# A change to a kernel

A Trainium2 kernel in raw Bass. Each change is traced through the code before it is run; then its result is given, and at the end why.

## The inputs

From the reference program:

~~~python
kernel_name = 'mk_seq_preln_d1_jaxref_r4_13ca23'
~~~

The reference program's inputs, by name, type and shape:

~~~text
L0_attn_x: float32 [8, 512, 256]
L0_attn_wq: float32 [256, 256]
L0_attn_wk: float32 [256, 256]
L0_attn_wv: float32 [256, 256]
L0_attn_wo: float32 [256, 256]
L0_attn_wg1: float32 [256, 128]
L0_attn_wg2: float32 [128, 256]
L0_attn_norm_w: float32 [256]
L0_ffn_centroids: float32 [8, 256]
L0_ffn_ln_g: float32 [8, 256]
L0_ffn_ln_b: float32 [8, 256]
L0_ffn_w1: float32 [8, 1024, 256]
L0_ffn_b1: float32 [8, 1024]
L0_ffn_w2: float32 [8, 256, 1024]
L0_ffn_b2: float32 [8, 256]
~~~

## The kernel

This version passes the check below. Parts that the changes do not touch are left out, as marked.

~~~python
from contextlib import ExitStack
from collections import namedtuple
import numpy as np
import concourse.bass as bass
from concourse import mybir
ALU = mybir.AluOpType
ACT = mybir.ActivationFunctionType
F32 = mybir.dt.float32
BF16 = mybir.dt.bfloat16
F32R = mybir.dt.float32r
I32 = mybir.dt.int32
U8 = mybir.dt.uint8
AX_X = mybir.AxisListType.X
P = 128
EPS = 1e-5
Step = namedtuple("Step", "half par of")
def before(s, n):
    v = s.par - n
    return Step(s.half + v // s.of, v % s.of, s.of)
def number(s):
    return s.half * s.of + s.par
def need(eng, sem, per, s, k):
    base = per * s.par + k + 1
    if not isinstance(s.half, int):
        eng.wait_ge(sem, s.half * (s.of * per) + base)
    elif s.of * per * s.half + base > 1:
        eng.wait_ge(sem, s.of * per * s.half + base)
def start_at_one(eng, sems):
    for s in sems:
        eng.sem_inc(s, 1)
def build_program(nc, x, wq, wk, wv, wo, wg1, wg2, norm_w, centroids_t, ln_g, ln_b, w1_t, b1, w2_t, b2, out):
    NSEQ, T, D = x.shape
    G1 = wg1.shape[1]
    E = b2.shape[0]
    F = w1_t.shape[1] // (E * (D // P))
    TJ = T // P
    DC = D // P
    H = D // P
    NCH = H * TJ
    FC = F // P
    N = NSEQ * T
    NT = N // P
    TILES = NT + E - 1
    TS = TILES + 1
    LEVELS = 7
    HALF = P // 2
    QSCALE = (2.0 * P) ** -0.5
    RW = 2 * D + 1
    SKIP = 2 * N
    SLOTS = 4
    PAIRS = NCH // 2
    LAST = (TILES - 1) // SLOTS
    assert D == 2 * P and T == 4 * P and G1 == P and NSEQ % 2 == 0 and E == 8
    rows = nc.dram_tensor("routed_rows", (N, RW), F32, kind="Internal").ap()
    ctx = ExitStack()
    with ctx:
        def sb(name, shape, dt):
            return ctx.enter_context(nc.sbuf_tensor(name, shape, dt))
        def sem(name):
            return ctx.enter_context(nc.semaphore(name))
        w1_sb = sb("w1_sb", [P, E * DC * F], F32)
        PHASE1_AB = 24576
        ARENA = 33808
# ... lines 64 to 66 left out
            def __init__(self, at, end):
                self.at, self.end = at, end
            def take(self, n):
                self.at += n
                assert self.at <= self.end, (self.at, self.end)
                return arena[:, self.at - n:self.at]
            def take_rounded(self, name, n):
                self.take(n)
                return nc.alloc_sbuf_tensor_at(name, [P, n], F32R, offset=arena_at + 4 * (self.at - n))[:, :]
# ... lines 76 to 103 left out
        mask_f = xn2[:, 0:LEVELS * 2 * HALF]
# ... lines 105 to 115 left out
        WIDE = NT * E
# ... lines 117 to 141 left out
        masks = sb("masks", [P, LEVELS * NCH * HALF], U8)
# ... lines 143 to 148 left out
        cent_sb = sb("cent_sb", [P, DC * E], F32)
# ... lines 150 to 168 left out
        bank_a = [ctx.enter_context(nc.psum_tensor(f"bank_a{i}", [P, 512], F32)) for i in range(2)]
        bank_l = [ctx.enter_context(nc.psum_tensor(f"bank_l{i}", [P, 512], F32)) for i in range(2)]
        bank_b = [ctx.enter_context(nc.psum_tensor(f"bank_b{i}", [P, 512], F32)) for i in range(2)]
        bank_c = [ctx.enter_context(nc.psum_tensor(f"bank_c{i}", [P, 512], F32)) for i in range(2)]
# ... lines 173 to 176 left out
        s_wvg = sem("wvg_loaded")
        s_wo_in = sem("wo_loaded")
        s_small = sem("small_loaded")
# ... lines 180 to 185 left out
        s_wo = sem("wo_scaled")
# ... lines 187 to 229 left out
        s_xn2t = sem("xn2t_ready")
# ... lines 231 to 257 left out
        s_mask = sem("mask_made")
        def tiles(buf, w=D):
            return buf.rearrange("p (j d) -> p j d", d=w)
        def tree(buf, l):
            n = H * T
            at = 0 if l == 0 else 2 * n - (2 * n >> l)
            return buf[:, at:at + (n >> l)]
        def halves(ap, l):
            return ap.rearrange("p (n two h) -> p n two h", two=2, h=2 ** l)
        def factor(buf, h, l, second):
            n = P >> (l + 1)
            return strided(tree(buf, l), h * TJ * 2 * n + 1 - second, [2 * n, TJ], [2, n], [0, 2 ** l])
        def strided(base, at, *dims):
            return bass.AP(base.tensor, base.offset + at, [list(base.ap[0]), *[list(d) for d in dims]])
        K_EVEN, Q_EVEN, Q_ODD, K_ODD = 0, P, 2 * P, 3 * P
        PAIR = 4 * P
        def keys(buf, h=None):
            n = PAIRS if h is None else PAIRS // H
            return strided(buf, 0 if h is None else h * n * PAIR, [PAIR, n], [K_ODD - K_EVEN, 2], [1, P])
        def queries(buf):
            return strided(buf, Q_EVEN, [PAIR, PAIRS], [1, 2 * P])
        def chunk(buf, h, c, which):
            at = (h * TJ // 2 + c // 2) * PAIR + which[c % 2]
            return buf[:, at:at + P]
        KEY, QUERY = (K_EVEN, K_ODD), (Q_EVEN, Q_ODD)
        def level_queries(buf, m, l):
            h = 2 ** l
            return strided(buf, m * PAIR + Q_EVEN + h, [Q_ODD - Q_EVEN - h, 2], [2 * h, P // (2 * h)], [1, h])
        def updated(buf, h, l, second):
            w = 2 ** l
            return strided(buf, h * TJ * 2 * P + second * (P + w), [2 * P, TJ], [2 * w, P // (2 * w)], [1, w])
        def mixed_from(buf, h, l, odd):
            w = 2 ** l
            return strided(buf, h * TJ * 2 * P + odd * (K_ODD + w), [PAIR, PAIRS // H], [2 * w, P // (2 * w)], [1, w])
        def mixed_to(buf, h, l, odd):
            w = 2 ** l
            return strided(buf, h * (PAIRS // H) * P + odd * w, [P, PAIRS // H], [2 * w, P // (2 * w)], [1, w])
        def picked(buf, l, odd):
            h = 2 ** l
            return strided(buf, P if odd else h, [2 * P, PAIRS], [2 * h, P // (2 * h)], [1, h])
        def split_chunks(ap):
            return ap.rearrange("p (m two s) -> p m two s", two=2, s=P)
        def packed(ap, l):
            return ap.rearrange("p (n h) -> p n h", h=2 ** l)
        x_t = x.rearrange("b (j p) d -> b p j d", p=P)
        rows_t = rows.rearrange("(b j p) r -> b p j r", p=P, j=TJ)
        def seq_rows(ap, s):
            if isinstance(s.half, int):
                return ap[number(s)]
            return ap[bass.ds(number(s), 1)].squeeze(0)
        def need_apart(eng, sem, per, s, k):
            need(eng, sem, per, s, k)
            eng.sem_inc(s_held, 1)
        def column(buf, t):
            if isinstance(t.half, int):
                return buf[:, number(t):number(t) + 1]
            return buf[:, bass.ds(number(t), 1)]
        def aff_of(c):
            if isinstance(c.half, int):
                return aff[:, number(c) * TJ * E:(number(c) + 1) * TJ * E]
            return aff[:, bass.ds(number(c) * (TJ * E), TJ * E)]
        def expert_of(t):
            if isinstance(t.half, int):
                return tile_expert[0:1, number(t):number(t) + 1]
            return tile_expert[0:1, bass.ds(number(t), 1)]
        def ones_wide():
            return ones[:, 0:1].broadcast_to([P, WIDE])
        def low_w2(eng, t, n):
            e = eng.value_load(expert_of(t), min_val=0, max_val=E - 1)
            need(eng, s_ye, 1, before(t, 2), 1)
            need(eng, s_wh, 2, t, n + 1)
            w = FC * D // 2
            eng.tensor_tensor(w2_low[t.par % 2][:, n * w:(n + 1) * w], w2_sb[:, bass.ds(e * (FC * D) + n * w, w)],
                              w2_high[t.par % 2][:, n * w:(n + 1) * w], ALU.subtract).then_inc(s_wl[n], 1)
        block = ctx.enter_context(nc.Block())
        def pipeline(eng, step):
            def at(i):
                a = Step(i // 2, i % 2, 2)
                step(a if i < NSEQ else None, before(a, 1) if 0 < i <= NSEQ else None, before(a, 2) if i > 1 else None,
                     before(a, -1) if i + 1 < NSEQ else None)
            for i in range(2):
                at(i)
            with eng.Fori(1, NSEQ // 2 - 1) as half:
                for par in range(2):
                    a = Step(half, par, 2)
                    step(a, before(a, 1), before(a, 2), before(a, -1))
            for i in range(NSEQ - 2, NSEQ + 2):
                at(i)
        def rounds(eng, turn):
            for i in range(SLOTS):
                turn(Step(0, i, SLOTS))
            with eng.Fori(1, LAST - 1) as r:
                for i in range(SLOTS):
                    turn(Step(r, i, SLOTS))
            for i in range((LAST - 1) * SLOTS, TILES):
                turn(Step(i // SLOTS, i % SLOTS, SLOTS))
        def exists(t):
            return not isinstance(t.half, int) or number(t) < TILES
        @block.sync
        def _(sp):
# ... lines 358 to 362 left out
            def step(a, b, c, nxt):
                if nxt is not None and b is not None:
                    need_apart(sp, s_xn, TJ, b, TJ)
                    sp.dma_start(tiles(x_sb[nxt.par]), seq_rows(x_t, nxt)).then_inc(s_x[nxt.par], 16)
# ... lines 367 to 369 left out
                if c is not None:
# ... lines 371 to 373 left out
                    sp.dma_start(seq_rows(rows_t, c), tiles(row_sb, RW)).then_inc(s_row_out, 16)
                if a is None and b is not None:
                    need(sp, s_o, 2, b, 2)
                    need(sp, s_og, 2, b, 2)
# ... lines 378 to 380 left out
            pipeline(sp, step)
            need(sp, s_y, 2, Step(NSEQ // 2 - 1, 1, 2), 2)
            sp.wait_ge(s_row_out, 16 * NSEQ + 16)
            sp.dma_start(b2_sb, b2.rearrange("e f -> (e f)").partition_broadcast(P)).then_inc(s_b2, 16)
        @block.gpsimd
        def _(pool):
            start_at_one(pool, [*s_ve.values(), *s_rstd.values(), s_tree, s_qk, s_q0, s_base, s_take, s_put, s_wl[1]])
            made = 0
            def own(ins):
                nonlocal made
                made += 1
                ins.then_inc(s_setup, 1)
                pool.wait_ge(s_setup, made)
# ... lines 394 to 402 left out
            def make_masks():
                pool.memset(mask_f, 1.0).then_inc(s_setup, 1)
                for side in range(2):
                    pool.wait_ge(s_setup, made + 1 + side * 2 * LEVELS)
                    for l in range(LEVELS):
                        h = 2 ** l
                        for odd in range(2):
                            at = (2 * l + odd) * HALF
                            view = mask_f[:, at:at + HALF].rearrange("p (n h) -> p n h", h=h)
                            sign = -1 if side else 1
                            pool.affine_select(out=view, in_=view, compare_op=ALU.is_ge, fill=0.0,
                                               base=(1 + odd) * h - 1 if side else -odd * h,
                                               pattern=[[-sign * 2 * h, HALF // h], [0, h]],
                                               channel_multiplier=sign).then_inc(s_setup, 1)
                pool.wait_ge(s_setup, made + 1 + 4 * LEVELS)
                pool.sem_inc(s_mask, 1)
            def norm(n, s):
                need_apart(pool, s_mom[n], TJ, s, TJ)
                pool.tensor_scalar(var_eps[n][:, :], mom[n][:, :, 1], EPS, None, ALU.add).then_inc(s_ve[n], 1)
                need(pool, s_ve[n], 1, s, 1)
                pool.tensor_tensor(rstd[n][:, :], var_eps[n][:, :], minus_half[:, :], ALU.pow).then_inc(s_rstd[n], 1)
            def step(a, b, c, nxt):
# ... lines 425 to 427 left out
                if a is not None:
                    dec = decay[a.par]
                    need(pool, s_f0, H, a, H)
                    need(pool, s_state, 5, before(a, 2), 5)
                    for l in range(1, LEVELS + 1):
                        if l > 1:
                            need(pool, s_tree, LEVELS, a, l - 1)
                        two = tree(dec, l - 1).rearrange("p (n two) -> p n two", two=2)
                        pool.tensor_tensor(tree(dec, l), two[:, :, 0], two[:, :, 1], ALU.mult).then_inc(s_tree, 1)
# ... lines 437 to 450 left out
                if c is not None:
                    need(pool, s_zn, TJ, c, 0)
                    norm("z", c)
                    need(pool, s_xn2, TJ, c, TJ)
                    pool.wait_ge(s_row_out, number(c) * 16 + 16)
                    pool.tensor_tensor(tiles(row_sb, RW)[:, :, D:2 * D], tiles(x1), tiles(xn2), ALU.add).then_inc(s_base, 1)
            norm("x", Step(0, 0, 2))
            make_masks()
            pipeline(pool, step)
            pool.wait_ge(s_aff, NSEQ + 1)
            made += 1 + 4 * LEVELS
            own(pool.iota(iota_r, pattern=[[1, P]], base=0, channel_multiplier=0, allow_small_or_imprecise_dtypes=True))
            own(pool.affine_select(out=below, in_=ones[:, :], compare_op=ALU.is_gt, fill=0.0, base=0,
# ... lines 464 to 467 left out
            def gather(t):
                p = t.par
                need(pool, s_yo, 1, before(t, SLOTS), 1)
                pool.tensor_copy(take_now[:, p:p + 1], column(take_idx, t)).then_inc(s_take, 1)
                need_apart(pool, s_take, 1, t, 1)
                pool.indirect_dma_start(out=gathered[p], out_offset=None, in_=rows,
                                        in_offset=bass.IndirectOffsetOnAxis(ap=take_now[:, p:p + 1], axis=0)).then_inc(s_rows[p], 16)
            def scatter(t):
                p = t.par
                if not isinstance(t.half, int) or t.half > 0:
                    pool.wait_ge(s_out[p], t.half * 16)
                pool.tensor_copy(put_now[:, p:p + 1], column(put_idx, t)).then_inc(s_put, 1)
                need_apart(pool, s_put, 1, t, 1)
                need_apart(pool, s_yo, 1, t, 1)
                pool.indirect_dma_start(out=out, out_offset=bass.IndirectOffsetOnAxis(ap=put_now[:, p:p + 1], axis=0),
                                        in_=y_out[p], in_offset=None, bounds_check=N - 1, oob_is_err=False).then_inc(s_out[p], 16)
            for p in range(SLOTS):
                gather(Step(0, p, SLOTS))
            low_w2(pool, Step(0, 0, SLOTS), 1)
            def turn(t):
                if exists(before(t, -1)):
                    low_w2(pool, before(t, -1), 1)
                if exists(before(t, -SLOTS)):
                    gather(before(t, -SLOTS))
                scatter(t)
# ... lines 493 to 496 left out
        def _(act):
            start_at_one(act, [s_mix, s_xn, s_f, s_on, s_xnt, s_k, s_qs, s_g1, s_v, s_gate, s_kt, s_ont, s_xn2, s_xn2t, s_aff, s_alpha, s_zn, s_xl, s_now, s_wh, s_hr])
            act.dma_start(wg1_sb.rearrange("p (c n) -> p c n", c=DC), wg1.rearrange("(c p) n -> p c n", p=P)).then_inc(s_wvg, 16)
            act.dma_start(wv_sb.rearrange("p (c n) -> p c n", c=DC), wv.rearrange("(c p) n -> p c n", p=P)).then_inc(s_wvg, 16)
            act.dma_start(wg2_sb, wg2).then_inc(s_wvg, 16)
            act.dma_start(wo_sb.rearrange("p (c n) -> p c n", c=DC), wo.rearrange("(c p) n -> p c n", p=P)).then_inc(s_wo_in, 16)
            act.dma_start(norm_col[:, :], norm_w).then_inc(s_wo_in, 16)
            act.dma_start(cent_sb[:, :], centroids_t).then_inc(s_small, 16)
            act.dma_start(g_col[:, :], ln_g).then_inc(s_small, 16)
            act.dma_start(b_col[:, :], ln_b).then_inc(s_small, 16)
            act.dma_start(b1_col[:, :], b1).then_inc(s_small, 16)
            for e in range(E):
                act.dma_start(w1_sb[:, e * DC * F:(e + 1) * DC * F], w1_t[:, e * DC * F:(e + 1) * DC * F]).then_inc(s_w1, 16)
            def copy(dst, src):
                return act.activation(dst, src, ACT.Copy)
            def mix(b, l, h):
                need(act, s_lev, H * LEVELS, b, H * (l - 1) + h + 1 if l > 0 else 0)
                if l == 0:
                    need(act, s_k, H, b, h + 1)
                for odd in range(2):
                    if l > 0:
                        need(act, s_up, 2 * H * LEVELS, b, 2 * (H * (l - 1) + h) + odd + 1)
                    copy(mixed_to(k_mix[l % 2], h, l, odd), mixed_from(kq[b.par], h, l, odd)).then_inc(s_mix, 1)
            def normed(n, dst, src, s, j, done):
                act.activation(dst, tiles(src)[:, j], ACT.Identity, bias=shift[n][:, j:j + 1],
                               scale=rstd[n][:, j:j + 1]).then_inc(done, 1)
            def x_norm(a):
                need(act, s_shift["x"], 1, a, 1)
                need(act, s_tp, DC, a, 0)
                for j in range(TJ):
                    normed("x", tiles(xn)[:, j], x_sb[a.par], a, j, s_xn)
            def xn_copy(a, i):
                need(act, s_tp, DC, a, i + 1)
                if i == 0:
                    need(act, s_gz, 2, a, 0)
                copy(xn_t[:, i * T:(i + 1) * T], bank_a[i][:, :]).then_inc(s_xnt, 1)
            def k_sigmoid(a, h):
                need(act, s_kz, H, a, h + 1)
                if h == 0:
                    need(act, s_k7, 1, before(a, 2), 1)
                act.activation(keys(kq[a.par], h), split_chunks(bank_a[h][:, :]), ACT.Sigmoid).then_inc(s_k, 1)
            def one_minus_k(a, h):
                if h == 0:
                    need(act, s_up, 2 * H * LEVELS, before(a, 2), 2 * H * LEVELS)
                need(act, s_k, H, a, h + 1)
                act.activation(split_chunks(tree(decay[a.par], 0)[:, h * T:(h + 1) * T]), keys(kq[a.par], h), ACT.Copy,
                               bias=1.0, scale=-1.0).then_inc(s_f, 1)
            def q_sigmoid(a, h):
                need(act, s_qz, H, a, h + 1)
                if h == 0:
                    need(act, s_qk, 1, a, 0)
                    need(act, s_q0, 1, a, 0)
                act.activation(q_raw[:, h * T:(h + 1) * T], bank_a[h][:, :], ACT.Sigmoid).then_inc(s_qs, 1)
            def o_norm(c, j):
                need(act, s_shift["o"], 1, c, 1)
                normed("o", tiles(o_sb)[:, j], o_sb, c, j, s_on)
            def o_copy(c, i):
                need(act, s_ot, DC, c, i + 1)
                if i == 0:
                    need(act, s_y, 2, c, 0)
                copy(o_t[:, i * T:(i + 1) * T], bank_c[i][:, :]).then_inc(s_ont, 1)
            def g1_copy(a):
                need(act, s_g1z, 1, a, 1)
                copy(g1_t, bank_a[0][:, :]).then_inc(s_g1, 1)
            def k_tok_copies(b):
                need(act, s_k7, 1, b, 1)
                need(act, s_kv, 2, b, 0)
                copy(k_tok[:, 0:512], bank_b[0][:, :]).then_inc(s_kt, 1)
                copy(k_tok[:, 512:768], bank_b[1][:, 0:256]).then_inc(s_kt, 1)
            def xn2_norm(c):
                need(act, s_shift["u"], 1, c, 1)
                need(act, s_base, 1, c, 0)
                need(act, s_stat["z"], TJ, c, 0)
                need(act, s_t2, DC, c, 0)
                for j in range(TJ):
                    normed("u", tiles(xn2)[:, j], x1, c, j, s_xn2)
            def xn2_copies(c):
                need(act, s_affz, 1, c, 0)
                for i in range(DC):
                    need(act, s_t2, DC, c, i + 1)
                    copy(xn2_t[:, i * T:(i + 1) * T], bank_c[i][:, :]).then_inc(s_xn2t, 1)
            def v_copy(a, i):
                if i == 0:
                    need(act, s_o, 2, before(a, 2), 2)
                need(act, s_vz, 2, a, i + 1)
                copy(v_sb[a.par][:, i * 512:(i + 1) * 512], bank_a[1 - i][:, :]).then_inc(s_v, 1)
            def gate_sigmoid(a, i):
                if i == 0:
                    need(act, s_og, 2, before(a, 2), 2)
                need(act, s_gz, 2, a, i + 1)
                act.activation(gate[a.par][:, i * 512:(i + 1) * 512], bank_a[1 - i][:, :], ACT.Sigmoid).then_inc(s_gate, 1)
            def affinities(c):
                need(act, s_affz, 1, c, 1)
                need(act, s_best, 1, c, 1)
                copy(aff_of(c), bank_c[0][:, 0:TJ * E]).then_inc(s_aff, 1)
                act.activation(tiles(row_sb, RW)[:, :, 2 * D], aff_best[:, :], ACT.Sigmoid).then_inc(s_alpha, 1)
            def zn_norm(c):
                need(act, s_shift["z"], 1, c, 1)
                act.wait_ge(s_row_out, number(c) * 16 + 16)
                for j in range(TJ):
                    normed("z", tiles(row_sb, RW)[:, j, 0:D], xn2, c, j, s_zn)
            def step(a, b, c, nxt):
                def of(s, f, *args):
                    if s is not None:
                        f(s, *args)
# ... lines 602 to 638 left out
                of(c, affinities)
            x_norm(Step(0, 0, 2))
            pipeline(act, step)
            act.wait_ge(s_small, 64)
            act.wait_ge(s_idx, 3)
            def gains(t):
                e = act.value_load(expert_of(t), min_val=0, max_val=E - 1)
                need(act, s_zt, 1, t, 1)
                need(act, s_h, 2, before(t, 2), 2)
                for i in range(DC):
                    act.activation(xl_t[t.par % 2][:, i * P:(i + 1) * P], bank_b[0][:, i * P:(i + 1) * P], ACT.Identity,
                                   bias=b_col[:, bass.ds(e * DC + i, 1)], scale=g_col[:, bass.ds(e * DC + i, 1)]).then_inc(s_xl, 1)
            def copy_w1(t, n):
                e = act.value_load(expert_of(t), min_val=0, max_val=E - 1)
                need(act, s_h, 2, before(t, 1), n + 1)
                w = slice(n * F // 2, (n + 1) * F // 2)
                src = w1_sb[:, bass.ds(e * (DC * F), DC * F)].rearrange("p (c f) -> p c f", c=DC)
                copy(w1_now.rearrange("p (c f) -> p c f", c=DC)[:, :, w], src[:, :, w]).then_inc(s_now, 1)
            def high_w2(t, n):
                e = act.value_load(expert_of(t), min_val=0, max_val=E - 1)
                need(act, s_ye, 1, before(t, 2), 1)
                w = FC * D // 2
                copy(w2_high[t.par % 2][:, n * w:(n + 1) * w], w2_sb[:, bass.ds(e * (FC * D) + n * w, w)]).then_inc(s_wh, 1)
            def relu(t):
                need(act, s_ye, 1, t, 0)
                for i in range(2):
                    need(act, s_hb, 2, t, i + 1)
                    w = slice(i * F // 2, (i + 1) * F // 2)
                    act.activation(h_high[:, w], h_sb[:, w], ACT.Relu).then_inc(s_hr, 1)
# ... lines 668 to 682 left out
            act.wait_ge(s_row_out, 16 * NSEQ + 16)
            t0, t1 = Step(0, 0, SLOTS), Step(0, 1, SLOTS)
            for n in range(2):
                copy_w1(t0, n)
# ... lines 687 to 694 left out
        def _(pe):
            start_at_one(pe, [s_tp, s_kz, s_qz, s_g1z, s_vz, s_gz, s_dz, s_lev, s_k7, s_kv, s_o, s_ot, s_y, s_t2, s_affz, s_zt, s_h, s_ye])
            def level(b, l, h):
                buf = kq[b.par]
                if l == 0:
                    need(pe, s_q0, 1, b, 1)
                need(pe, s_mix, 2 * H * LEVELS, b, 2 * (H * l + h + 1))
                need(pe, s_pick, 2 * LEVELS, b, 2 * max(l - 1, 0))
                for m in range(h * PAIRS // H, (h + 1) * PAIRS // H):
                    bank = bank_l[l % 2][:, m * P:(m + 1) * P].rearrange("p (two n h) -> p two n h", two=2, h=2 ** l)
                    ins = pe.matmul(bank, k_mix[l % 2][:, m * P:(m + 1) * P], level_queries(buf, m, l), start=True, stop=True)
                ins.then_inc(s_lev, 1)
            def transposes(a, i):
                need(pe, s_xn, TJ, a, TJ)
                need(pe, s_at0, H, a, 0)
                for j in range(TJ):
                    m = pe.transpose(bank_a[i][:, j * P:(j + 1) * P], tiles(xn)[:, j, i * P:(i + 1) * P], ident[:, :])
                m.then_inc(s_tp, 1)
            def channels(w, width, h, bank, i):
                return pe.matmul(bank[:, :], w[:, i * width + h * P:i * width + (h + 1) * P], xn_t[:, i * T:(i + 1) * T],
                                 start=(i == 0), stop=(i == DC - 1))
            def k_proj(a, h, i):
                need(pe, s_xnt, DC, a, max(h, i) + 1)
                m = channels(wk_sb, D, h, bank_a[h], i)
                if i == DC - 1:
                    m.then_inc(s_kz, 1)
            def q_proj(a, h, i):
                need(pe, s_k, H, a, h + 1)
                m = channels(wq_sb, D, h, bank_a[h], i)
                if i == DC - 1:
                    m.then_inc(s_qz, 1)
            def g1_proj(a):
                need(pe, s_q, H, a, 1)
                for i in range(DC):
                    m = channels(wg1_sb, G1, 0, bank_a[0], i)
                m.then_inc(s_g1z, 1)
            def v_proj(a, half):
                if half == 0:
                    need(pe, s_q, H, a, 2)
                else:
                    need(pe, s_g1, 1, a, 1)
                for j in range(2):
                    for i in range(DC):
                        t0 = i * T + (2 * half + j) * P
                        m = pe.matmul(bank_a[1 - half][:, j * D:(j + 1) * D], xn_t[:, t0:t0 + P], wv_sb[:, i * D:(i + 1) * D],
                                      start=(i == 0), stop=(i == DC - 1))
                m.then_inc(s_vz, 1)
            def gate_proj(a, half):
                need(pe, s_g1, 1, a, 1)
                need(pe, s_v, 2, a, half + 1)
                for j in range(2):
                    t0 = (2 * half + j) * P
                    m = pe.matmul(bank_a[1 - half][:, j * D:(j + 1) * D], g1_t[:, t0:t0 + P], wg2_sb[:, :], start=True, stop=True)
                m.then_inc(s_gz, 1)
            def diagonal(a, h):
                need(pe, s_qk, 1, a, 1)
                need(pe, s_gate, 2, a, h + 1)
                pe.matmul(bank_a[1 - h][:, :], ones[:, :], qk[:, h * T:(h + 1) * T], start=True, stop=True).then_inc(s_dz, 1)
            def k_transposes(b):
                need(pe, s_up, 2 * H * LEVELS, b, 2 * H * LEVELS)
                need(pe, s_og, 2, b, 0)
                for c in range(TJ - 1):
                    for h in range(H):
                        n = c * H + h
                        m = pe.transpose(bank_b[n // 4][:, n % 4 * P:(n % 4 + 1) * P],
                                         chunk(kq[b.par], h, c, KEY), ident[:, :])
                m.then_inc(s_k7, 1)
            def key_values(b):
                need(pe, s_v, 2, b, 2)
                for c in range(TJ - 1):
                    for h in range(H):
                        n = c * H + h
                        if n % 4 == 0:
                            need(pe, s_kt, 2, b, n // 4 + 1)
                        if n == 4:
                            m.then_inc(s_kv, 1)
                        m = pe.matmul(bank_b[n // 4][:, n % 4 * P:(n % 4 + 1) * P], k_tok[:, n * P:(n + 1) * P],
                                      v_sb[b.par][:, n * P:(n + 1) * P], start=True, stop=True)
                m.then_inc(s_kv, 1)
            def outputs(b, half, between=None):
                need(pe, s_pick, 2 * LEVELS, b, 2 * LEVELS)
                need(pe, s_state, 5, b, 5)
                for c in (2 * half, 2 * half + 1):
# ... lines 778 to 782 left out
                            pe.matmul(dst, chunk(kq[b.par], h, c, QUERY), state[:, n * P:(n + 1) * P], start=True, stop=False)
                        m = pe.matmul(dst, attn_t[b.par][:, t0:t0 + P], v_sb[b.par][:, c * D + h * P:c * D + (h + 1) * P],
                                      start=(c == 0), stop=True)
                        if (c % 2, h) == (1, H - 1):
                            m.then_inc(s_o, 1)
                        if between is not None:
                            between(2 * (c * H + h))
                            between(2 * (c * H + h) + 1)
            def o_transposes(c, i):
                need(pe, s_on, TJ, c, TJ)
                if i == 0:
                    need(pe, s_aff, 1, c, 0)
                    need(pe, s_best, 1, c, 0)
                else:
                    need(pe, s_xn2t, DC, c, 0)
                for j in range(TJ):
                    m = pe.transpose(bank_c[i][:, j * P:(j + 1) * P], tiles(o_sb)[:, j, i * P:(i + 1) * P], ident[:, :])
                m.then_inc(s_ot, 1)
            def out_proj(c, half, j):
                need(pe, s_ont, DC, c, DC)
                for i in range(DC):
                    t0 = i * T + (2 * half + j) * P
                    m = pe.matmul(bank_c[half][:, j * D:(j + 1) * D], o_t[:, t0:t0 + P], wo_sb[:, i * D:(i + 1) * D],
                                  start=(i == 0), stop=(i == DC - 1))
                if j == 1:
                    m.then_inc(s_y, 1)
            def xn2_transposes(c):
                need(pe, s_xn2, TJ, c, TJ)
                need(pe, s_x1, 2, c, 2)
                for i in range(DC):
                    for j in range(TJ):
                        m = pe.transpose(bank_c[i][:, j * P:(j + 1) * P], tiles(xn2)[:, j, i * P:(i + 1) * P], ident[:, :])
                    m.then_inc(s_t2, 1)
            def affinity(c, n):
                j, i = n // DC, n % DC
                if n == 0:
                    need(pe, s_xn2t, DC, c, DC)
                m = pe.matmul(bank_c[0][:, j * E:(j + 1) * E], xn2_t[:, i * T + j * P:i * T + (j + 1) * P],
                              cent_sb[:, i * E:(i + 1) * E], start=(i == 0), stop=(i == DC - 1))
                if n == DC * TJ - 1:
                    m.then_inc(s_affz, 1)
            def step(a, b, c, nxt):
                def of(s, f, *args):
                    if s is not None:
                        f(s, *args)
                of(b, level, 0, 0)
                of(a, transposes, 0)
                of(a, transposes, 1)
                of(b, level, 0, 1)
                of(a, k_proj, 0, 0)
                of(b, level, 1, 0)
                of(a, k_proj, 0, 1)
                of(b, level, 1, 1)
                of(a, k_proj, 1, 0)
                of(b, level, 2, 0)
                of(a, k_proj, 1, 1)
                of(b, level, 2, 1)
                of(a, q_proj, 0, 0)
                of(b, level, 3, 0)
                of(a, q_proj, 0, 1)
                of(b, level, 3, 1)
                of(c, o_transposes, 0)
                of(c, o_transposes, 1)
                of(b, level, 4, 0)
                of(a, q_proj, 1, 0)
                of(b, level, 4, 1)
                of(c, out_proj, 0, 0)
                of(b, level, 5, 0)
                of(c, out_proj, 0, 1)
                of(b, level, 5, 1)
                of(c, out_proj, 1, 0)
                of(b, level, 6, 0)
                of(c, out_proj, 1, 1)
                of(b, level, 6, 1)
                of(a, q_proj, 1, 1)
                of(b, k_transposes)
                of(a, g1_proj)
                of(b, key_values)
                of(a, v_proj, 0)
                of(a, v_proj, 1)
                of(a, gate_proj, 0)
                if a is None:
                    of(b, outputs, 0)
                    of(b, outputs, 1)
                    of(c, xn2_transposes)
                    for n in range(DC * TJ):
                        of(c, affinity, n)
                    return
                of(c, xn2_transposes)
                of(a, gate_proj, 1)
                of(a, diagonal, 0)
                if b is not None:
                    outputs(b, 0, None if c is None else lambda n: affinity(c, n))
                of(a, diagonal, 1)
                of(b, outputs, 1)
            pe.wait_ge(s_const, 1)
            pe.wait_ge(s_wqk, 32)
            pe.wait_ge(s_wvg, 48)
            pe.wait_ge(s_wo, DC)
            pe.wait_ge(s_small, 64)
            pipeline(pe, step)
            pe.wait_ge(s_r, 5)
            pe.wait_ge(s_const, 2)
            pe.matmul(bank_a[0][:, 0:WIDE], below, onehot, start=True, stop=True)
            pe.matmul(bank_a[1][:, 0:WIDE], ones[:, :], onehot, start=True, stop=True).then_inc(s_rank, 1)
            for g in range(4):
                pe.wait_ge(s_hot, g + 4)
                for t in range(g * NT // 4, (g + 1) * NT // 4):
                    m = pe.matmul(bank_b[1][:, 0:3 * TS], lo_hot[:, t * P:(t + 1) * P], hi_hot[:, t * 3 * TS:(t + 1) * 3 * TS],
                                  start=(t == 0), stop=(t == NT - 1))
            m.then_inc(s_inv, 1)
            def z_transposes(t):
                p = t.par
                pe.wait_ge(s_rows[p], t.half * 16 + 16)
                need(pe, s_xl, DC, t, 0)
                for i in range(DC):
                    m = pe.transpose(bank_b[0][:, i * P:(i + 1) * P], gathered[p][:, i * P:(i + 1) * P], ident[:, :])
                m.then_inc(s_zt, 1)
            def up(t):
                need(pe, s_xl, DC, t, DC)
                for k in range(FC):
                    if k % 4 == 0:
                        need(pe, s_hb, 2, before(t, 1), k // 4 + 1)
                        need(pe, s_now, 2, t, k // 4 + 1)
                    for i in range(DC):
                        m = pe.matmul(bank_a[k // 4][:, k % 4 * P:(k % 4 + 1) * P], w1_now[:, i * F + k * P:i * F + (k + 1) * P],
                                      xl_t[t.par % 2][:, i * P:(i + 1) * P], start=(i == 0), stop=(i == DC - 1))
                    if k % 4 == 3:
                        m.then_inc(s_h, 1)
            def down(t):
                p = t.par % 2
                need(pe, s_yb, 1, before(t, 2), 1)
                for k in range(FC):
                    if k % 4 == 0:
                        need(pe, s_hr, 2, t, k // 4 + 1)
                        need(pe, s_hl, 2, t, k // 4 + 1)
                        need(pe, s_wh, 2, t, k // 4 + 1)
                        need(pe, s_wl[k // 4], 1, t, 1)
                    for n, (h, w) in enumerate(((h_low, w2_high), (h_high, w2_low), (h_high, w2_high))):
                        m = pe.matmul(bank_c[p][:, 0:D], h[:, k * P:(k + 1) * P], w[p][:, k * D:(k + 1) * D],
                                      start=(k == 0 and n == 0), stop=(k == FC - 1 and n == 2))
                m.then_inc(s_ye, 1)
            pe.wait_ge(s_idx, 3)
            pe.wait_ge(s_w1, 16 * E)
            z_transposes(Step(0, 0, SLOTS))
            z_transposes(Step(0, 1, SLOTS))
            up(Step(0, 0, SLOTS))
            pe.wait_ge(s_w2, 16 * E)
            def turn(t):
                if exists(before(t, -1)):
                    up(before(t, -1))
                if exists(before(t, -2)):
                    z_transposes(before(t, -2))
                down(t)
            rounds(pe, turn)
        @block.vector
        def _(dve):
            start_at_one(dve, [*s_stat.values(), *s_mom.values(), *s_shift.values(), s_f0, s_q, s_up, s_pick, s_state, s_og,
                               s_x1, s_at0, s_best, s_hb, s_wl[0], s_hl, s_yb, s_yo])
            def sums(n, src, js):
                for j in js:
                    dve.bn_stats(stat[n][:, j, :], tiles(src)[:, j]).then_inc(s_stat[n], 1)
            def moments(n, s):
                for j in range(TJ):
                    need_apart(dve, s_stat[n], TJ, s, j + 1)
                    dve.bn_aggr(mom[n][:, j, :], stat[n][:, j, :]).then_inc(s_mom[n], 1)
            def stats(n, src, s):
                sums(n, src, range(TJ))
                moments(n, s)
            def shifts(n, s):
                need(dve, s_rstd[n], 1, s, 1)
                dve.scalar_tensor_tensor(out=shift[n][:, :], in0=mom[n][:, :, 0], scalar=-1.0, in1=rstd[n][:, :],
                                         op0=ALU.mult, op1=ALU.mult).then_inc(s_shift[n], 1)
            def x_stats(a):
                dve.wait_ge(s_x[a.par], a.half * 16 + 16)
                stats("x", x_sb[a.par], a)
            def update(b, l, h):
                need(dve, s_lev, H * LEVELS, b, H * l + h + 1)
                if l > 0:
                    need(dve, s_tree, LEVELS, b, l)
                    need(dve, s_up, 2 * H * LEVELS, b, 2 * (H * (l - 1) + h + 1))
                for second in range(2):
                    half = updated(kq[b.par], h, l, second)
                    dve.tensor_tensor(half, half, factor(decay[b.par], h, l, second), ALU.mult).then_inc(s_up, 1)
            def pick(b, l):
                if l == 0:
                    need_apart(dve, s_at0, H, b, H)
                else:
                    need_apart(dve, s_pick, 2 * LEVELS, b, 2 * l)
                for odd in range(2):
                    m0 = (2 * l + odd) * PAIRS * HALF
                    mask = masks[:, m0:m0 + PAIRS * HALF].rearrange("p (m n h) -> p m n h", m=PAIRS, h=2 ** l)
                    scores = bank_l[l % 2][:, :].rearrange("p (m two s) -> p m two s", m=PAIRS, two=2)[:, :, odd, :]
                    dve.copy_predicated(picked(attn_t[b.par], l, odd), mask, scores.rearrange("p m (n h) -> p m n h", h=2 ** l)).then_inc(s_pick, 1)
            def attn_diagonal(a, h):
                need(dve, s_o, 2, before(a, 2), 2)
                need(dve, s_dz, H, a, h + 1)
                dve.tensor_tensor(attn_t[a.par][:, h * T:(h + 1) * T].rearrange("p (n t) -> p n t", t=P),
                                  bank_a[1 - h][:, :].rearrange("p (n t) -> p n t", t=P),
                                  ident[:, :].unsqueeze(1).broadcast_to([P, TJ, P]), ALU.mult).then_inc(s_at0, 1)
            def largest(c):
                need(dve, s_affz, 1, c, 1)
                need(dve, s_alpha, 1, c, 0)
                dve.tensor_reduce(aff_best[:, :], bank_c[0][:, 0:TJ * E].rearrange("p (j e) -> p j e", e=E), AX_X,
                                  ALU.max).then_inc(s_best, 1)
            def decays(a, h):
                need(dve, s_f, H, a, h + 1)
                f = tree(decay[a.par], 0)[:, h * T:(h + 1) * T]
                dve.scalar_tensor_tensor(out=f, in0=f, scalar=0.5, in1=f, op0=ALU.is_equal,
                                         op1=ALU.subtract).then_inc(s_f0, 1)
            def q_mult(a, h):
                need(dve, s_qs, H, a, h + 1)
                dve.tensor_tensor(q_raw[:, h * T:(h + 1) * T], bank_a[h][:, :], q_raw[:, h * T:(h + 1) * T],
                                  ALU.mult).then_inc(s_q, 1)
            def residual(c, half):
                need(dve, s_y, 2, c, half + 1)
                if half == 0:
                    dve.wait_ge(s_xres, number(c) * 16 + 16)
                    need(dve, s_base, 1, c, 0)
                w = slice(half * 512, half * 512 + 512)
                dve.tensor_tensor(x1[:, w], bank_c[half][:, :], x_res[:, w], ALU.add).then_inc(s_x1, 1)
            def states(b):
                need(dve, s_kv, 2, b, 1)
                f7 = tree(decay[b.par], LEVELS)
                dve.tensor_copy(state[:, 0:D], bank_b[0][:, 0:D]).then_inc(s_state, 1)
                for c in range(1, TJ - 1):
# ... lines 1009 to 1018 left out
            def gating(b, i):
                if i == 0:
                    need(dve, s_gate, 2, b, 2)
                    need(dve, s_ot, DC, b, 0)
                need(dve, s_o, 2, b, i + 1)
                w = slice(i * 512, i * 512 + 512)
                dve.scalar_tensor_tensor(out=o_sb[:, w], in0=bank_b[i][:, :], scalar=QSCALE, in1=gate[b.par][:, w],
                                         op0=ALU.mult, op1=ALU.mult).then_inc(s_og, 1)
            def step(a, b, c, nxt):
                def of(s, f, *args):
                    if s is not None:
                        f(s, *args)
                def output(b, largest_of=None, diagonal_of=None):
                    of(diagonal_of, attn_diagonal, 0)
                    of(b, gating, 0)
                    if b is not None:
                        need(dve, s_og, 2, b, 1)
                        sums("o", o_sb, (0, 1))
                    of(largest_of, largest)
                    of(diagonal_of, attn_diagonal, 1)
                    of(b, gating, 1)
                def level(l):
                    of(b, update, l, 0)
                    if l > 0:
                        of(b, pick, l - 1)
                    of(b, update, l, 1)
# ... lines 1045 to 1050 left out
                if c is not None:
                    need(dve, s_on, TJ, c, 0)
                    shifts("o", c)
                level(2)
                level(3)
                of(a, decays, 0)
                level(4)
                of(a, decays, 1)
                level(5)
                of(a, q_mult, 0)
                level(6)
                of(b, pick, 6)
                if c is not None:
                    residual(c, 0)
                    residual(c, 1)
                of(a, q_mult, 1)
                if c is not None:
                    need(dve, s_x1, 2, c, 2)
                    stats("u", x1, c)
                if a is None:
                    of(b, states)
                    if c is not None:
                        need(dve, s_xn2, TJ, c, 0)
                        shifts("u", c)
                    of(b, output)
                    if c is not None:
                        need(dve, s_xn2, TJ, c, TJ)
                        stats("z", xn2, c)
                        need(dve, s_zn, TJ, c, 0)
                        shifts("z", c)
                        largest(c)
                    return
                if c is not None:
                    need(dve, s_xn2, TJ, c, 0)
                    shifts("u", c)
                of(nxt, x_stats)
                of(b, states)
                if c is not None:
                    need(dve, s_xn2, TJ, c, TJ)
                    stats("z", xn2, c)
                if nxt is not None:
                    need(dve, s_xn, TJ, nxt, 0)
                    shifts("x", nxt)
                if c is not None:
                    need(dve, s_zn, TJ, c, 0)
                    shifts("z", c)
                output(b, c, a)
            dve.wait_ge(s_wo_in, 32)
            for i in range(DC):
                dve.tensor_scalar(wo_sb[:, i * D:(i + 1) * D], wo_sb[:, i * D:(i + 1) * D], norm_col[:, i:i + 1], None,
                                  ALU.mult).then_inc(s_wo, 1)
            x_stats(Step(0, 0, 2))
            shifts("x", Step(0, 0, 2))
            dve.wait_ge(s_mask, 1)
            dve.tensor_copy(masks[:, :].rearrange("p (l m s) -> p l m s", m=PAIRS, s=HALF),
                            mask_f.rearrange("p (l s) -> p l s", s=HALF).unsqueeze(2).broadcast_to([P, 2 * LEVELS, PAIRS, HALF])).then_inc(s_mask, 1)
            dve.wait_ge(s_mask, 2)
            pipeline(dve, step)
            done = 0
            def own(ins):
                nonlocal done
                done += 1
                ins.then_inc(s_r, 1)
                dve.wait_ge(s_r, done)
            def te(ap):
                return ap.rearrange("p (t e) -> p t e", e=E)
            def over_t(ap):
                return ap.unsqueeze(1).broadcast_to([P, NT, E])
            def over_e(ap):
                return ap.unsqueeze(2).broadcast_to([P, NT, E])
            dve.wait_ge(s_aff, NSEQ + 1)
            dve.wait_ge(s_zn, TJ * NSEQ + 1)
            dve.wait_ge(s_base, NSEQ + 1)
            own(dve.tensor_reduce(aff_max, te(aff[:, :]), AX_X, ALU.max))
            own(dve.tensor_tensor(te(is_max), te(aff[:, :]), over_e(aff_max), ALU.is_equal))
            own(dve.scalar_tensor_tensor(out=te(is_max), in0=te(is_max), scalar=-float(E), in1=over_t(iota_e[:, :]),
                                         op0=ALU.mult, op1=ALU.add))
            own(dve.tensor_reduce(first, te(is_max), AX_X, ALU.min))
            own(dve.scalar_tensor_tensor(out=te(onehot), in0=over_t(iota_e[:, :]), scalar=-float(E), in1=over_e(first),
                                         op0=ALU.add, op1=ALU.is_equal))
            dve.wait_ge(s_rank, 1)
            own(dve.tensor_copy(count_e.rearrange("p (e t) -> p t e", e=E), te(bank_a[1][:, 0:WIDE])))
            own(dve.tensor_tensor_scan(out=cum_e, data0=ones_wide(), data1=count_e, initial=0.0, op0=ALU.mult, op1=ALU.add))
            upto = small[:, 0:E]
            n_e = small[:, E:2 * E]
            prior = small[:, 2 * E:3 * E]
            n_up = small[:, 3 * E:4 * E]
            nt_e = small[:, 4 * E:5 * E]
            t_upto = small[:, 5 * E:6 * E]
            off = small[:, 6 * E:7 * E]
            own(dve.tensor_copy(upto, cum_e.rearrange("p (e t) -> p e t", e=E)[:, :, NT - 1]))
            own(dve.tensor_reduce(n_e, count_e.rearrange("p (e t) -> p e t", e=E), AX_X, ALU.add))
            own(dve.tensor_tensor(prior, upto, n_e, ALU.subtract))
            own(dve.tensor_scalar(n_up, n_e, float(P - 1), None, ALU.add))
            own(dve.tensor_copy(ntile_i[:, 0:E], n_up))
            own(dve.tensor_scalar(ntile_i[:, E:2 * E], ntile_i[:, 0:E], 7, None, ALU.arith_shift_right))
            own(dve.tensor_copy(nt_e, ntile_i[:, E:2 * E]))
            own(dve.tensor_tensor_scan(out=t_upto, data0=ones[:, 0:E], data1=nt_e, initial=0.0, op0=ALU.mult, op1=ALU.add))
            own(dve.tensor_tensor(off, t_upto, nt_e, ALU.subtract))
            own(dve.scalar_tensor_tensor(out=off, in0=off, scalar=float(P), in1=prior, op0=ALU.mult, op1=ALU.subtract))
            own(dve.tensor_tensor(cum_e, cum_e, count_e, ALU.subtract))
            own(dve.tensor_tensor(te(place), te(bank_a[0][:, 0:WIDE]), cum_e.rearrange("p (e t) -> p t e", e=E), ALU.add))
# ... lines 1153 to 1161 left out
            wide = [P, NT, TS]
            dve.tensor_tensor(hot[:, :, 0, :], iota_t[:, :].unsqueeze(1).broadcast_to(wide), hi_f.unsqueeze(2).broadcast_to(wide),
                              ALU.is_equal).then_inc(s_hot, 1)
            dve.wait_ge(s_hot, 1)
            dve.tensor_scalar(hot[:, :, 1, :], hot[:, :, 0, :], iota_p[:, 0:1], None, ALU.mult).then_inc(s_hot, 1)
            dve.tensor_tensor(hot[:, :, 2, :], hot[:, :, 0, :], iota_t[:, 0:NT].unsqueeze(2).broadcast_to(wide),
                              ALU.mult).then_inc(s_hot, 1)
            dve.wait_ge(s_const, 2)
            lo3 = lo_hot.rearrange("p (t r) -> p t r", r=P)
            for g in range(4):
                n = NT // 4
                dve.tensor_tensor(lo3[:, g * n:(g + 1) * n], iota_r.unsqueeze(1).broadcast_to([P, n, P]),
                                  lo_f[:, g * n:(g + 1) * n].unsqueeze(2).broadcast_to([P, n, P]), ALU.is_equal).then_inc(s_hot, 1)
            own(dve.tensor_tensor(ge_f[:, 0:TS * (E - 1)].rearrange("p (s e) -> p s e", e=E - 1),
                                  iota_t[:, :].unsqueeze(2).broadcast_to([P, TS, E - 1]),
                                  t_upto[:, 0:E - 1].unsqueeze(1).broadcast_to([P, TS, E - 1]), ALU.is_ge))
            own(dve.tensor_reduce(texp_f, ge_f[:, 0:TS * (E - 1)].rearrange("p (s e) -> p s e", e=E - 1), AX_X, ALU.add))
            dve.tensor_copy(tile_expert[:, :], texp_f).then_inc(s_idx, 1)
# ... lines 1180 to 1188 left out
            def bias_h(t, n):
                e = dve.value_load(expert_of(t), min_val=0, max_val=E - 1)
                need(dve, s_hl, 2, t, 0)
                need(dve, s_h, 2, t, n + 1)
                b = b1_col[:, bass.ds(e * FC + n * FC // 2, FC // 2)]
                dve.tensor_tensor(h_sb[:, n * 512:(n + 1) * 512].rearrange("p (k t) -> p k t", t=P),
                                  bank_a[n][:, :].rearrange("p (k t) -> p k t", t=P),
                                  b.unsqueeze(2).broadcast_to([P, FC // 2, P]), ALU.add).then_inc(s_hb, 1)
            def low_h(t):
                for n in range(2):
                    need(dve, s_hr, 2, t, n + 1)
                    w = slice(n * F // 2, (n + 1) * F // 2)
                    dve.scalar_tensor_tensor(out=h_low[:, w], in0=h_sb[:, w], scalar=0.0, in1=h_high[:, w],
                                             op0=ALU.max, op1=ALU.subtract).then_inc(s_hl, 1)
            def finish(t):
                p = t.par
                e = dve.value_load(expert_of(t), min_val=0, max_val=E - 1)
                need(dve, s_ye, 1, t, 1)
                need(dve, s_yo, 1, t, 0)
                dve.tensor_tensor(y_sb, bank_c[p % 2][:, 0:D], b2_sb[:, bass.ds(e * D, D)], ALU.add).then_inc(s_yb, 1)
                need(dve, s_yb, 1, t, 1)
                if not isinstance(t.half, int) or t.half > 0:
                    dve.wait_ge(s_out[p], t.half * 16)
                dve.scalar_tensor_tensor(out=y_out[p], in0=y_sb, scalar=gathered[p][:, 2 * D:2 * D + 1],
                                         in1=gathered[p][:, D:2 * D], op0=ALU.mult, op1=ALU.add).then_inc(s_yo, 1)
            def turn(t):
                one = before(t, -1) if exists(before(t, -1)) else None
                low_h(t)
                if one is not None:
                    bias_h(one, 0)
                if not isinstance(t.half, int) or number(t) > 0:
                    finish(before(t, 1))
                if one is not None:
                    bias_h(one, 1)
                    low_w2(dve, one, 0)
            for n in range(2):
                bias_h(Step(0, 0, SLOTS), n)
            low_w2(dve, Step(0, 0, SLOTS), 0)
            rounds(dve, turn)
            finish(Step(LAST, (TILES - 1) % SLOTS, SLOTS))
def kernel(**inputs):
    import concourse.bacc as bacc
    from concourse.bass_utils import run_bass_kernel_spmd
    def columns(a):
        n, d = a.shape
        return a.reshape(n, d // P, P).transpose(2, 0, 1).reshape(P, -1)
    def odd_reversed(a):
        a = a.reshape(-1, 2, P, a.shape[-1])
        return np.stack([a[:, 0], a[:, 1, ::-1]], axis=1)
    g = {k.replace("L0_", ""): np.asarray(v) for k, v in inputs.items()}
    E, F, D = g["ffn_w1"].shape
# ... lines 1240 to 1251 left out
    args = [nc.dram_tensor(k, v.shape, mybir.dt.from_np(v.dtype), kind="ExternalInput").ap() for k, v in arrays.items()]
    shape = g["attn_x"].shape
    out = nc.dram_tensor("out", (shape[0] * shape[1], shape[2]), F32, kind="ExternalOutput").ap()
# ... lines 1255 to 1258 left out
~~~

## The check

Each version is built for the chip and then run in the instruction-level simulator with its race detector on. The run must end, and the outputs must be finite and agree with the reference within bounds. A version can fail by a data race, a semaphore race, a deadlock, NaN or inf, wrong values, a read of memory that it has not written, or a refusal by the build. The simulator fills memory that was never written with NaN and refuses most reads of bytes that still belong to an earlier tile.

## Change 1, to the kernel above

~~~diff
--- before.py
+++ after.py
@@ -825,6 +825,9 @@
                 def of(s, f, *args):
                     if s is not None:
                         f(s, *args)
+                if c is not None and isinstance(c.half, int) and number(c) == 0:
+                    pe.wait_ge(s_wo, DC)
+                    pe.wait_ge(s_small, 64)
                 of(b, level, 0, 0)
                 of(a, transposes, 0)
                 of(a, transposes, 1)
@@ -856,6 +859,8 @@
                 of(b, level, 6, 1)
                 of(a, q_proj, 1, 1)
                 of(b, k_transposes)
+                if b is None:
+                    pe.wait_ge(s_wvg, 48)
                 of(a, g1_proj)
                 of(b, key_values)
                 of(a, v_proj, 0)
@@ -877,9 +882,6 @@
                 of(b, outputs, 1)
             pe.wait_ge(s_const, 1)
             pe.wait_ge(s_wqk, 32)
-            pe.wait_ge(s_wvg, 48)
-            pe.wait_ge(s_wo, DC)
-            pe.wait_ge(s_small, 64)
             pipeline(pe, step)
             pe.wait_ge(s_r, 5)
             pe.wait_ge(s_const, 2)
@@ -1095,16 +1097,17 @@
                     need(dve, s_zn, TJ, c, 0)
                     shifts("z", c)
                 output(b, c, a)
+                if b is None:
+                    dve.wait_ge(s_mask, 1)
+                    dve.tensor_copy(masks[:, :].rearrange("p (l m s) -> p l m s", m=PAIRS, s=HALF),
+                                    mask_f.rearrange("p (l s) -> p l s", s=HALF).unsqueeze(2).broadcast_to([P, 2 * LEVELS, PAIRS, HALF])).then_inc(s_mask, 1)
+                    dve.wait_ge(s_mask, 2)
+            x_stats(Step(0, 0, 2))
+            shifts("x", Step(0, 0, 2))
             dve.wait_ge(s_wo_in, 32)
             for i in range(DC):
                 dve.tensor_scalar(wo_sb[:, i * D:(i + 1) * D], wo_sb[:, i * D:(i + 1) * D], norm_col[:, i:i + 1], None,
                                   ALU.mult).then_inc(s_wo, 1)
-            x_stats(Step(0, 0, 2))
-            shifts("x", Step(0, 0, 2))
-            dve.wait_ge(s_mask, 1)
-            dve.tensor_copy(masks[:, :].rearrange("p (l m s) -> p l m s", m=PAIRS, s=HALF),
-                            mask_f.rearrange("p (l s) -> p l s", s=HALF).unsqueeze(2).broadcast_to([P, 2 * LEVELS, PAIRS, HALF])).then_inc(s_mask, 1)
-            dve.wait_ge(s_mask, 2)
             pipeline(dve, step)
             done = 0
             def own(ins):
~~~

### Trace

1. The diff, hunk by hunk.
 - PE `step`, top: adds `pe.wait_ge(s_wo, DC)` and `pe.wait_ge(s_small, 64)` under `c is not None and isinstance(c.half, int) and number(c) == 0`. Touches the semaphores for wo_sb and cent_sb.
 - PE `step`, after `k_transposes`: adds `pe.wait_ge(s_wvg, 48)` under `b is None`. Touches wg1_sb, wv_sb, wg2_sb.
 - PE before `pipeline`: removes the waits on s_wvg, s_wo and s_small.
 - DVE `step`, end: adds the wait on s_mask, the copy of mask_f into masks, and the wait for s_mask 2, under `b is None`.
 - DVE before `pipeline`: x_stats and shifts move ahead of the wo_sb scaling, and the mask block is removed.

2. DVE preamble order. x_stats waits s_x[0] at 16, and shifts waits s_rstd["x"], which pool raises in `norm("x", Step(0, 0, 2))`, its call before `make_masks()`. That norm needs only s_mom["x"], from the same x_stats. The scaling then waits `s_wo_in, 32`, fed by two DMAs on the Activation queue. No printed instruction in x_stats or shifts needs wo_sb. No cycle appears.

3. When does the DVE mask block run? At i=0, b is None and a is present, so the code reaches the end of `step`. At i=NSEQ+1, b is None too, but a is None and the earlier `return` leaves first. Each middle trip has a b. The block therefore runs once, and s_mask goes 0, 1 (pool), 2 (DVE), as before. First reader of masks: `pick(b, 0)` at i=1, behind `dve.wait_ge(s_mask, 2)` on the same engine. That read is ordered.

4. Could mask_f be overwritten while it waits longer? It is xn2[:, 0:896], since 7*2*64 = 896. The printed writer of xn2 is Activation's `xn2_norm(c)`, first for c number 0 at i=2. It waits `s_shift["u"]` at c, which DVE raises at i=2, after it has passed s_mask 2 at the end of i=0. The printed overwrite is closed. Other aliases lie in left-out arena lines and are not judged.

5. Could the late mask block hang the pipeline? At i=0 DVE reaches it after attn_diagonal(a,0) and (a,1), waiting s_dz. PE's diagonals need s_qk and s_gate; no printed line of that path waits on s_mask. Pool makes the masks before entering its pipeline, and `make_masks` waits only on s_setup counts that pool increments. Pool's s_mask increment therefore does not depend on DVE's mask copy. No cycle in the printed lines.

6. The s_wvg wait. At i=0 PE does transposes, k_proj (wk_sb) and q_proj (wq_sb), then the new wait for 48, then g1_proj, v_proj and gate_proj. The 48 is three DMAs of 16: wg1, wv, wg2. Those three loads are all covered before first use. At i=NSEQ+1 the wait is met already. This one closes.

7. The s_wo and s_small guard needs the type of c on its first appearance. `pipeline` runs `at(0)` and `at(1)` in Python with c None. Then comes `with eng.Fori(1, NSEQ // 2 - 1) as half`, where `a = Step(half, par, 2)` and c is `before(a, 2)`. For par 0: v = -2, v // 2 = -1, v % 2 = 0, so c = Step(half + (-1), 0, 2). half is a loop value, so c.half is not an int. The helper `seq_rows` branches on exactly this difference. At half = 1 the runtime number is 0, yet the Python guard is false when the body is built, so no wait is emitted in the loop.

8. Does the static tail supply it? It runs i = NSEQ-2 to NSEQ+1, with c numbers NSEQ-4 to NSEQ-1. Number 0 occurs there only if NSEQ = 4. `rounds` has the same form, its tail starting at (LAST-1)*SLOTS, so the loop end is exclusive. With 8 sequences the loop covers i = 2 to 5, the tail c numbers are 4 to 7, and neither wait exists anywhere on PE. NSEQ is the first size of `x.shape`, and the inputs list L0_attn_x as [8, 512, 256]. WIDE = NT*E must fit a 512-column bank, allowing NSEQ up to 16, and a dynamic loop in the middle is useful only from 6 upward. An NSEQ above 4 is the likely reading.

9. Is wo_sb ordered otherwise? At i=2 out_proj waits s_ont, which follows s_on, `s_shift["o"]` and DVE instructions later than the scaling. The Trainium skill's PSUM page states that the VectorE queue is strict FIFO, so a later DVE increment may cover the scaling. This buffer may survive without s_wo.

10. Is cent_sb ordered otherwise? Its writer is `act.dma_start(cent_sb[:, :], centroids_t).then_inc(s_small, 16)`. Its PE reader is `affinity`: `pe.matmul(bank_c[0][...], xn2_t[...], cent_sb[...])`, guarded by s_xn2t. Activation raises s_xn2t from copies, but its own printed `act.wait_ge(s_small, 64)` stands after its pipeline. DVE and pool have no printed wait on s_small. The issuing engine's later copies prove nothing about the transfer: the Trainium skill's page DMA: Bandwidth & Descriptors gives the full completion count as the ordering an author has. With no wait on 64, the DMA write of cent_sb and the first affinity matmul have nothing between them. In time the load would be long finished, so the values would probably be right, but the accesses are unordered.

11. Weighing. The mask move and the s_wvg move close on printed lines. The cent_sb read loses its only wait whenever the dynamic loop holds sequence 0 as c, on every schedule. The detector should name that pair before any output is compared. A pass would require an NSEQ at which c number 0 has an integer half, or a left-out wait on s_small that reaches PE. The forecast is a data race between the cent_sb load and PE's affinity matmul.

Verdict before the run: it fails with a data race (chance of passing: 17 in 100).

### Result

The version failed with a data race.

~~~text
RaceCondition: Single-core race (core 0)
READ(cent_sb) without proper synchronization with prior op WRITE(cent_sb) that updates small_loaded to 16, but this READ only waited on small_loaded >= 0. The prior op is SDMA packets on HWDGE queue of Activation (qActDynamicHW) engines 0,1,2,3,4,5,6,7,8,9,10,11,12,13,14,15 (#5 on engine 0).
Prior Instruction I-1324 : ACT DMACopy out=[dt.float32@cent_sb_set:[[16, 128], [1, 16]]] in=[dt.float32@centroids_set:[[16, 128], [1, 16]]] queue=qActDynamicHW mode=Copy oob_is_err=True cce_op=AluOpType.bypass single_packet=False ant_dge_precooked=True  update:S[small_loaded]+=16
Current Instruction I-4591 :  PE Matmult wait:S[xn2t_ready]>=R[PE_tmp_4478] out=[dt.float32@bank_c0_set:[[512, 128], [1, 8]]] in=[dt.float32@cent_sb_set:[[16, 128], [1, 8]], dt.float32@arena_set+29696:[[33808, 128], [1, 128]]] start_tensor_calc=True stop_tensor_calc=False tile_size=(128, 128) tile_position=(0, 0) 
~~~

## Trying a fix

Steps 7, 8 and 10 found it: "small_loaded >= 0" on the Matmult that reads cent_sb shows that no `pe.wait_ge(s_small, 64)` preceded it. The waits need a place built statically before the loop. The end of trip 1 is the latest, and it restores s_wo too.

~~~diff
--- before.py
+++ after.py
@@ -826,7 +826,4 @@
                     if s is not None:
                         f(s, *args)
-                if c is not None and isinstance(c.half, int) and number(c) == 0:
-                    pe.wait_ge(s_wo, DC)
-                    pe.wait_ge(s_small, 64)
                 of(b, level, 0, 0)
                 of(a, transposes, 0)
@@ -881,4 +878,7 @@
                 of(a, diagonal, 1)
                 of(b, outputs, 1)
+                if b is not None and c is None:
+                    pe.wait_ge(s_wo, DC)
+                    pe.wait_ge(s_small, 64)
             pe.wait_ge(s_const, 1)
             pe.wait_ge(s_wqk, 32)
~~~

Only trip 1 has a b and no c, so both waits are built once, before any c reaches PE. The four s_small loads and the two s_wo scalings need nothing from PE's later work, so no cycle arises. The remaining risk is a second fault behind the first, such as a left-out arena alias of mask_f, which now stays live longer. The printed lines order its known overwrite, so a pass is likely. Chance of passing: 90 in 100.

The patched version passed the check.

The run confirms that waits built at the end of trip 1 restore the missing order; the patched version was not run on a chip. The patch cures the fault. The waits again stand ahead of all of PE's trip 2, where the change meant them to be, though the first reader of cent_sb there is `affinity`. A wait in `affinity` at n == 0 and one in `out_proj` would be nearer, but would repeat in every trip that has a c. So a place built statically before the loop is not needed for the order, only for a wait that is built once. No run tested the s_wo wait alone.

## Why change 1 failed

Before the change, `pe.wait_ge(s_small, 64)` stood ahead of `pipeline`, so it covered the unrolled trips and the loop alike. The rule comes from the message and the Trainium skill's page DMA: Bandwidth & Descriptors: only the full completion count says the data landed. The order is missing on a chip too. A late load would give wrong affinities, though the small early load has probably landed by then (not run).

The trace in hindsight. The forecast was right. Steps 7, 8 and 10 decided it, and they hold.

The result settles the doubt of step 8. The waits were missing, so c number 0 occurs only inside the dynamic loop, as with 8 sequences. It also rules out the left-out wait that step 11 allowed for.

Step 9's view of wo_sb fits the result: `out_proj` stands before `affinity` in the step, yet the message names only cent_sb. The DVE chain through `s_shift["o"]` likely orders wo_sb. Step 4 left other aliases of the mask memory to unprinted arena lines; the patched version keeps the late mask copy and passes the check.

To carry over. When a one-time wait moves into a step shared by unrolled trips and a `Fori` body, work out on which trip its Python guard is true at build time. A guard asking for an integer index emits nothing if the index it tests for occurs only inside the dynamic loop and is not an int there.
